# A change to a kernel

A Trainium2 kernel in raw Bass. Each change is traced through the code before it is run; then its result is given, and at the end why.

## The inputs

From the reference program:

~~~python
kernel_name = 'mk_adaln_d1_jaxref_r8_82b8c5'
_drawn_inputs = setup_inputs
def setup_inputs(seed: int=0):
    np.random.seed(seed)
    _w = jnp.asarray
    def _L0_attn_setup():
        import jax, jax.numpy as jnp
        import numpy as np
        NUM_HEADS = 16
        HEAD_DIM = 64
        NEG_INF = -1000000000.0
        def rotary_embedding(x, seq_len, head_dim):
            positions = jnp.arange(seq_len)
            dim_pairs = jnp.arange(0, head_dim, 2)
            freqs = 1.0 / 10000.0 ** (dim_pairs / head_dim)
            angles = positions[:, None] * freqs[None, :]
            cos = jnp.cos(angles)[:, None, :]
            sin = jnp.sin(angles)[:, None, :]
            x1 = x[..., ::2]
            x2 = x[..., 1::2]
            out1 = x1 * cos - x2 * sin
            out2 = x1 * sin + x2 * cos
            return jnp.stack([out1, out2], axis=-1).reshape(x.shape)
        key = jax.random.key(seed)
        k1, k2, k3 = jax.random.split(key, 3)
        batch, seq_len, embed_dim = (2, 256, 128)
        x = jax.random.normal(k1, (batch, seq_len, embed_dim), dtype=jnp.float32)
        W_qkv = jax.random.normal(k2, (embed_dim, 3 * NUM_HEADS * HEAD_DIM), dtype=jnp.float32) * 0.02
        W_out = jax.random.normal(k3, (NUM_HEADS * HEAD_DIM, embed_dim), dtype=jnp.float32) * 0.02
        return {'x': x, 'W_qkv': W_qkv, 'W_out': W_out}
    _L0_attn_in = _L0_attn_setup()
    def _L0_ffn_setup():
        import jax, jax.numpy as jnp
        import numpy as np
        B, S, H, E, K, I = (4, 256, 128, 8, 2, 512)
        GATE_EPS = 1e-06
        LN_EPS = 1e-05
        key = jax.random.key(seed)
        k0, k1, k2, k3 = jax.random.split(key, 4)
        x = jax.random.normal(k0, (B, S, H), jnp.float32)
        gate_w = jax.random.normal(k1, (E, H), jnp.float32) * np.float32(np.sqrt(2.0 / (H + E)))
        expert_bias = jnp.zeros((E,), jnp.float32)
        w_up = jax.random.normal(k2, (E, I, H), jnp.float32) * np.float32(np.sqrt(2.0 / (H + I)))
        w_down = jax.random.normal(k3, (E, H, I), jnp.float32) * np.float32(np.sqrt(2.0 / (H + I)))
        return {'x': x, 'gate_w': gate_w, 'expert_bias': expert_bias, 'w_up': w_up, 'w_down': w_down}
    _L0_ffn_in = _L0_ffn_setup()
    _L0_c = _w((lambda *s: np.random.randn(*s).astype(np.float32) * 0.05)(8, 128))
    _L0_wmod = _w((lambda *s: np.random.randn(*s).astype(np.float32) * 0.05)(128, 6 * 128) * 128 ** (-0.5))
    _d = {'L0_attn_x': _L0_attn_in['x'], 'L0_attn_W_qkv': _L0_attn_in['W_qkv'], 'L0_attn_W_out': _L0_attn_in['W_out'], 'L0_ffn_gate_w': _L0_ffn_in['gate_w'], 'L0_ffn_expert_bias': _L0_ffn_in['expert_bias'], 'L0_ffn_w_up': _L0_ffn_in['w_up'], 'L0_ffn_w_down': _L0_ffn_in['w_down'], 'L0_c': _L0_c, 'L0_wmod': _L0_wmod}
    _x0 = _d['L0_attn_x']
    _d['L0_attn_x'] = jax.random.normal(jax.random.fold_in(jax.random.key(seed), 1), (8, 512, 128), dtype=_x0.dtype)
    del _x0
    return _d
def setup_inputs(seed=0):
    import zlib
    import numpy as np
    out = dict(_drawn_inputs(seed))
    spreads = {'L0_ffn_expert_bias': (0.0, 0.1)}
    factors = {'L0_attn_W_qkv': 5.764, 'L0_attn_W_out': 6.161}
    for name, (base, spread) in spreads.items():
        noise = np.random.default_rng([zlib.crc32(name.encode()), seed]).standard_normal(out[name].shape)
        drawn = base * np.exp(spread * noise) if base else spread * noise
        out[name] = jnp.asarray(drawn.astype(out[name].dtype))
    for name, factor in factors.items():
        out[name] = (out[name] * factor).astype(out[name].dtype)
    return out
~~~

## The kernel

This version passes the check below. Parts that the changes do not touch are left out, as marked.

~~~python
from contextlib import ExitStack
import concourse.bass as bass
from concourse import mybir
F32 = mybir.dt.float32
F32R = mybir.dt.float32r
I32 = mybir.dt.int32
ACT = mybir.ActivationFunctionType
ALU = mybir.AluOpType
AX = mybir.AxisListType
P = 128
B, S, E = 8, 512, 128
NT = B * S // P
# ... lines 13 to 17 left out
NX, I = 8, 512
# ... lines 19 to 21 left out
NQ = NT // 4
GROUPS = ((0, NQ), (NQ, NT))
WH = NX * I // 2
ROW = E + 2 * NX
NTL = 2 * NT * P // S + NX - 1
REGION = B * S + S
SLOTS = NX * REGION + S
CONST = NT + P + 3 * NX + NX * NX + NTL
# ... lines 30 to 44 left out
def adaln_kernel(nc, x_in, w_qkv, w_out, gate_w, expert_bias, w_up, w_down, c_t, w_mod,
                 cos_in, sin_in, ident_in, tri_in, rank_in, const_in, out, xs, ys):
    ctx = ExitStack()
    with ctx:
        def sem(name):
            return ctx.enter_context(nc.semaphore(name))
        def sb(scope, name, shape, dt=F32):
            return scope.enter_context(nc.sbuf_tensor(name, shape, dt))
        ps = ctx.enter_context(nc.psum_tensor("ps", [P, 8, 512], F32))
        x_all = sb(ctx, "x_all", [P, NT, E])
        h_hi = sb(ctx, "h_hi", [P, NT * P], F32R)
        four = sb(ctx, "four", [P, 4, 2 * S])
        rows4 = sb(ctx, "rows4", [B, 4, E])
        ident = sb(ctx, "ident", [P, P])
        stats = sb(ctx, "stats", [P, NT, 6])
        mean = sb(ctx, "mean", [P, NT])
        rstd = sb(ctx, "rstd", [P, NT])
        tmp = sb(ctx, "tmp", [P, 4, NT])
# ... lines 63 to 67 left out
        d_fill, d_xs, s_fill, v_acc = (sem(n) for n in ("d_fill", "d_xs", "s_fill", "v_acc"))
# ... lines 69 to 160 left out
        every = sb(rt, "every", [P, P])
# ... lines 162 to 182 left out
        def columns(first_, count):
            return const[:, first_:first_ + count]
        tok2, upper = columns(0, NT), columns(NT, P)
        base0, steps, expert = (columns(NT + P + NX * i, NX) for i in range(3))
        upto = columns(NT + P + 3 * NX, NX * NX).rearrange("p (a b) -> p a b", a=NX)
        number = columns(NT + P + 3 * NX + NX * NX, NTL)
# ... lines 189 to 235 left out
        def r_norm(e, b, half):
            if half == 0:
                e.wait_ge(r_fac, b + 1)
                if due(b - 1):
                    e.wait_ge(d_xs, 16 * 2 * TB * (b - 1))
# ... lines 241 to 247 left out
        def r_features(e, b):
            e.wait_ge(r_xh, b + 1)
            for t in range(TB):
                mm = e.transpose(ps[:, BANK_R, t * P:(t + 1) * P], rows[b % 2][:, t, 0:E], ident[:])
# ... lines 252 to 259 left out
        def r_back(e, b):
            e.wait_ge(r_ht, b + 1)
            for t in range(TB):
                mm = e.transpose(ps[:, BANK_R, t * P:(t + 1) * P], ht2[:, t * P:(t + 1) * P], ident[:])
# ... lines 264 to 333 left out
        def r_tails(e, b):
# ... lines 335 to 340 left out
            if due(b - 1):
                e.wait_ge(d_xs, 16 * 2 * TB * (b - 1))
# ... lines 343 to 354 left out
        def r_places(e, b):
# ... lines 356 to 359 left out
            e.matmul(ps[:, BANK_R, NX:(TB + 1) * NX], every[:], cum[:].rearrange("p t x -> p (t x)"), start=False,
# ... lines 361 to 373 left out
        def r_slots(e, b):
# ... lines 375 to 380 left out
            if due(b - 1):
                e.wait_ge(d_xs, 16 * 2 * TB * (b - 1))
            e.tensor_copy(slots[b % 2][:].rearrange("p t k -> p k t"), at3[:]).then_inc(r_slot, 1)
        def r_scatter(e, b, first_, last):
# ... lines 385 to 388 left out
            for k in range(first_, last):
                e.indirect_dma_start(xs, bass.IndirectOffsetOnAxis(slots[b % 2][:, k // 2, k % 2:k % 2 + 1], 0),
                                     rows[b % 2][:, k // 2, :], None).then_inc(d_xs, 16)
# ... lines 392 to 465 left out
        def n_stats(e):
            tile_stats(e, NQ, NT)
            group_begin(e, s_dve, first_tick, 1, s_st, s_var)
        def n_factors(e):
            group_end(e, s_dve, first_tick, 1, s_root)
            n = slice(NQ, NT)
            e.scalar_tensor_tensor(out=minus1[:, n], in0=mean[:, n], scalar=-1.0, in1=rstd[:, n],
                                   op0=ALU.mult, op1=ALU.mult).then_inc(n_fac, 1)
        def n_rows(e, i, b, half):
            if half == 0:
                e.wait_ge(n_fac, 1)
                if due(i - 2):
                    e.wait_ge(d_xs, 16 * 2 * TB * (i - 2))
# ... lines 479 to 485 left out
        def n_turn(e, i):
            e.wait_ge(n_xh, i + 1)
            for t in range(TB):
                mm = e.transpose(ps[:, BANK_R, t * P:(t + 1) * P], rows[(i + 1) % 2][:, t, 0:E], ident[:])
# ... lines 490 to 527 left out
        h_lo = sb(att, "h_lo", [P, NT * P], F32R)
# ... lines 529 to 550 left out
        with ExitStack() as ph:
# ... lines 552 to 563 left out
            with nc.Block() as block:
                @block.sync
                def _(e):
# ... lines 567 to 584 left out
                def _(e):
                    e.dma_start(wm[:], w_mod).then_inc(d_m, 16)
                    e.dma_start(ident[:], ident_in).then_inc(d_i, 16)
# ... lines 588 to 607 left out
                def _(e):
# ... lines 609 to 616 left out
                    for b in range(B):
                        mm = e.matmul(ps[:, 4 + b // TB, b % TB * E:(b % TB + 1) * E],
                                      ident[0:B, b:b + 1].to_broadcast([B, P]), rows4[:, 0, :], start=True, stop=True)
                    mm.then_inc(s_gb, 1)
                    for b in range(FIRST):
# ... lines 622 to 625 left out
                        for t in range(TB):
                            mm = e.transpose(ps[:, b % 2, t * P:(t + 1) * P], xh[:, b % 2, t, :], ident[:])
                        mm.then_inc(s_tr, 1)
                @block.vector
                def _(e):
# ... lines 631 to 674 left out
                def _(e):
# ... lines 676 to 678 left out
                    e.memset(every[:], 1.0).then_inc(r_ones, 1)
# ... lines 680 to 685 left out
        with ExitStack() as ph:
# ... lines 687 to 773 left out
            def pe_turn_prob(e, q, u):
# ... lines 775 to 787 left out
                for unit in READ[u]:
                    for kk in range(TILES[unit // 2] + 1):
                        mm = e.transpose(ps[:, PT + at % 2, at_block * P:(at_block + 1) * P],
                                         prob[:, unit, kk * P:(kk + 1) * P], ident[:])
                        at_block += 1
                mm.then_inc(p_t, 1)
            def pe_turn_sum(e, q):
                e.wait_ge(a_rep, q.n + 1)
                e.wait_ge(v_tk, min(q.n + 3, STEPS))
                for i in range(TB):
                    mm = e.transpose(ps[:, W1, i * P:(i + 1) * P],
                                     rrep[:, i, :, :].rearrange("p j f -> p (j f)"), ident[:])
# ... lines 800 to 1033 left out
            def pool_slot(e, i, c):
                q0, _, q2 = pairs(i, c)
# ... lines 1036 to 1070 left out
            with nc.Block() as block:
                @block.sync
                def _(e):
                    all_slots(e, sp_slot)
                @block.tensor
                def _(e):
                    all_slots(e, pe_slot)
                @block.scalar
                def _(e):
# ... lines 1080 to 1084 left out
                def _(e):
# ... lines 1086 to 1089 left out
                def _(e):
# ... lines 1091 to 1099 left out
        with ExitStack() as ph:
# ... lines 1101 to 1105 left out
            y2 = plain[:, 0:NT * 2 * E].rearrange("p (n k f) -> p n k f", k=2, f=E)
            z = plain[:, NT * 2 * E:NT * 2 * E + B * S].rearrange("p (a t f) -> p a t f", a=B, f=E)
            minus = sb(ph, "minus", [P, NT])
            HALVES = 2
            NH2 = NT // HALVES
# ... lines 1111 to 1172 left out
            raw.append(hf[:].rearrange("p a t -> p (a t)"))
            raw.append(yy[:].rearrange("p a t -> p (a t)"))
            def weight(q):
                half = slice(NX // 2 * (q % 2), NX // 2 * (q % 2 + 1))
                return (raw[q].rearrange("p (x i) -> p x i", i=I), wall[:, half, 2 * (q // 2), :],
                        wall[:, half, 2 * (q // 2) + 1, :])
            def high(e, q):
                raw_, hi, lo = weight(q)
                e.wait_ge(d_e[q], 16)
                e.copy(hi, raw_).then_inc(s_whi, 1)
            def low(e, q):
                raw_, hi, lo = weight(q)
                e.wait_ge(s_whi, q + 1)
                e.tensor_tensor(lo, raw_, hi, op=ALU.subtract).then_inc(s_wlo, 1)
            def bank(e, q):
                e.wait_ge(d_e[q], 16)
                if q == 3:
                    e.wait_ge(r_base, B + 1)
                e.copy(ps[:, 4 * q - 8:4 * q - 4, :], raw[q].rearrange("p (a t) -> p a t", t=S)).then_inc(s_bank, 1)
            def low_of_bank(e, q):
                raw_, hi, lo = weight(q)
                e.wait_ge(s_whi, q + 1)
                e.wait_ge(s_bank, q - 1)
                e.tensor_tensor(lo, ps[:, 4 * q - 8:4 * q - 4, :], hi, op=ALU.subtract).then_inc(s_wlo, 1)
            def tile_table(e):
                done, tick = r_t, Count()
                full, heads, ends = (many[:, i, :] for i in range(3))
                which, before, row, col = (tiles[:, i, :] for i in range(4))
                def by_tile(a):
                    return a.unsqueeze(1).to_broadcast([P, NTL, NX])
                def by_expert(a):
                    return a.unsqueeze(2).to_broadcast([P, NTL, NX])
                e.wait_ge(r_base, B + 1)
                e.tensor_tensor(full, base[:], base0, op=ALU.subtract).then_inc(done, 1)
                e.wait_ge(done, tick.after(1))
                e.tensor_tensor(cross[:], full.unsqueeze(2).to_broadcast([P, NX, NX]),
                                steps.unsqueeze(1).to_broadcast([P, NX, NX]), op=ALU.is_gt).then_inc(done, 1)
                e.wait_ge(done, tick.after(1))
                e.tensor_reduce(heads, cross[:], AX.X, ALU.add).then_inc(done, 1)
                e.wait_ge(done, tick.after(1))
                e.tensor_tensor(cross[:], upto, heads.unsqueeze(1).to_broadcast([P, NX, NX]),
                                op=ALU.mult).then_inc(done, 1)
                e.wait_ge(done, tick.after(1))
                e.tensor_reduce(ends, cross[:], AX.X, ALU.add).then_inc(done, 1)
                e.wait_ge(done, tick.after(1))
                e.tensor_tensor(begun[:, 0], by_expert(number), by_tile(ends), op=ALU.is_ge).then_inc(done, 1)
                e.wait_ge(done, tick.after(1))
                e.tensor_tensor(begun[:, 1], begun[:, 0], by_tile(heads), op=ALU.mult).then_inc(done, 1)
                e.tensor_reduce(which, begun[:, 0], AX.X, ALU.add).then_inc(done, 1)
                e.wait_ge(done, tick.after(2))
                e.tensor_reduce(before, begun[:, 1], AX.X, ALU.add).then_inc(done, 1)
                e.tensor_scalar(col, which, NX - 1.0, None, ALU.min).then_inc(done, 1)
                e.wait_ge(done, tick.after(2))
                e.tensor_tensor(row, number, before, op=ALU.subtract).then_inc(done, 1)
                e.tensor_tensor(pick[:], by_expert(col), by_tile(expert), op=ALU.is_equal).then_inc(done, 1)
                e.tensor_scalar(table[:, 0, :], col, 4.0 * I, None, ALU.mult).then_inc(done, 1)
                e.wait_ge(done, tick.after(3))
                e.tensor_scalar(row, row, float(S), None, ALU.mult).then_inc(done, 1)
                e.tensor_scalar(which, which, float(REGION), None, ALU.mult).then_inc(done, 1)
                e.wait_ge(done, tick.after(2))
                e.tensor_tensor(row, row, which, op=ALU.add).then_inc(done, 1)
                e.wait_ge(done, tick.after(1))
                e.tensor_scalar(table[:, 1, :], row, float(NX * REGION), None, ALU.min).then_inc(v_table, 1)
            LATE = [(B, c) for c in range(4, 8)] + [(B + 1, c) for c in range(8)] + [(B + 2, c) for c in range(2)]
            NG = NTL * IC
            LAG = 3
            wt = [sb(ph, f"wt{p}", [P, 4, I], F32R) for p in range(3)]
            xg = sb(ph, "xg", [P, 3, TB, ROW])
            xt_hi = sb(ph, "xt_hi", [P, 2, S], F32R)
            xt_lo = sb(ph, "xt_lo", [P, 2, S], F32R)
            hh = sb(ph, "hh", [P, 4, S], F32R)
            hl = sb(ph, "hl", [P, 4, S], F32R)
            mine = sb(ph, "mine", [P, TB, 2, NX])
            to = sb(ph, "to", [P, 4, TB, 2])
            to_i = sb(ph, "to_i", [P, 4, TB], I32)
            gated = sb(ph, "gated", [P, TB, E])
            (p_x, p_up, p_dn, p_ty, a_xh, a_ge, a_hi, a_y, v_xl, v_hi, v_lo, v_mine, v_to, v_idx, v_y, v_g,
             d_wt0, d_wt1, d_wt2, d_xg0, d_xg1, d_xg2, d_ys0, d_ys1, d_ys2, d_ys3) = (
                sem("d_" + n) for n in (
                    "px", "up", "dn", "ty", "axh", "ge", "ahi", "ay", "vxl", "vhi", "vlo", "vmine", "vto", "vidx", "vy",
# ... lines 1253 to 1258 stand in the diff
                    e.wait_ge(v_xl, j)
                for t in range(TB):
                    mm = e.transpose(ps[:, bank_x, t * P:(t + 1) * P], xg[:, j % 3, t, 0:E], ident[:])
                mm.then_inc(p_x, 1)
            def pe_up(e, g):
                j, c = divmod(g, IC)
                if c == 0:
                    e.wait_ge(d_wt[j % 3], 16 * (j // 3 + 1))
                    e.wait_ge(v_xl, j + 1)
                if due(g - 3):
                    e.wait_ge(a_ge, g - 3)
                o, w = ps[:, g % 4, :], slice(c * P, (c + 1) * P)
                up_hi, up_lo = wt[j % 3][:, 0, w], wt[j % 3][:, 1, w]
                e.matmul(o, up_hi, xt_hi[:, j % 2, :], start=True, stop=False)
                e.matmul(o, up_hi, xt_lo[:, j % 2, :], start=False, stop=False)
                e.matmul(o, up_lo, xt_hi[:, j % 2, :], start=False, stop=True).then_inc(p_up, 1)
            def pe_down(e, g):
                j, c = divmod(g, IC)
                e.wait_ge(v_lo, g + 1)
                if c == 0 and due(j - 1):
                    e.wait_ge(a_y, j - 1)
                o, w = ps[:, bank_y + j % 2, :], slice(c * E, (c + 1) * E)
                dn_hi, dn_lo = wt[j % 3][:, 2, w], wt[j % 3][:, 3, w]
                e.matmul(o, dn_hi, hh[:, g % 4, :], start=(c == 0), stop=False)
                e.matmul(o, dn_hi, hl[:, g % 4, :], start=False, stop=False)
                e.matmul(o, dn_lo, hh[:, g % 4, :], start=False, stop=(c == IC - 1)).then_inc(p_dn, 1)
            def pe_y(e, j):
                e.wait_ge(a_y, j + 1)
                if due(j):
                    e.wait_ge(v_y, j)
                for t in range(TB):
                    mm = e.transpose(ps[:, bank_t, t * P:(t + 1) * P], yt[:, j % 2, t * P:(t + 1) * P], ident[:])
                mm.then_inc(p_ty, 1)
            def act_x(e, j):
                e.wait_ge(p_x, j + 1)
                if due(IC * (j - 1)):
                    e.wait_ge(p_up, IC * (j - 1))
                e.copy(xt_hi[:, j % 2, :], ps[:, bank_x, :]).then_inc(a_xh, 1)
            def act_y(e, j):
                e.wait_ge(p_dn, IC * (j + 1))
                if due(j - 1):
                    e.wait_ge(p_ty, j - 1)
                e.copy(yt[:, j % 2, :], ps[:, bank_y + j % 2, :]).then_inc(a_y, 1)
            def dve_x(e, j):
                e.wait_ge(a_xh, j + 1)
                e.tensor_tensor(xt_lo[:, j % 2, :], ps[:, bank_x, :], xt_hi[:, j % 2, :], op=ALU.subtract).then_inc(v_xl, 1)
            def dve_to(e, j):
                e.wait_ge(d_xg[j % 3], 16 * (j // 3 + 1))
                if due(j):
                    e.wait_ge(v_to, j)
                tail = xg[:, j % 3, :, E:ROW].rearrange("p t (x k) -> p t k x", k=2)
                e.tensor_tensor(mine[:], tail, pick[:, j, :].unsqueeze(1).unsqueeze(1).to_broadcast([P, TB, 2, NX]),
                                op=ALU.mult).then_inc(v_mine, 1)
                e.wait_ge(v_mine, j + 1)
                if due(j - 3):
                    e.wait_ge(d_ys[j % 4], 16 * TB * (j // 4))
                e.tensor_reduce(to[:, j % 4], mine[:], AX.X, ALU.add).then_inc(v_to, 1)
                e.wait_ge(v_to, j + 1)
                e.tensor_copy(to_i[:, j % 4, :], to[:, j % 4, :, 1]).then_inc(v_idx, 1)
            def dve_y(e, j):
                e.wait_ge(p_ty, j + 1)
                if due(j - 1):
                    e.wait_ge(d_ys[(j - 2) % 4], 16 * TB * ((j - 2) // 4 + 1))
                e.tensor_tensor(y4[:, j % 2], ps[:, bank_t, :].rearrange("p (t f) -> p t f", t=TB),
                                to[:, j % 4, :, 0:1].to_broadcast([P, TB, E]), op=ALU.mult).then_inc(v_y, 1)
            def over(b):
                return gb[:, b:b + 1, :].to_broadcast([P, TB, E])
            def dve_residual(e, b):
                n = slice(b * TB, (b + 1) * TB)
                if due(b):
                    e.wait_ge(v_g, 2 * b)
                e.tensor_tensor(gated[:], h_hi[:, b * S:(b + 1) * S].bitcast(F32).rearrange("p (t f) -> p t f", t=TB), over(b),
                                op=ALU.mult).then_inc(v_g, 1)
                e.wait_ge(v_g, 2 * b + 1)
                e.tensor_tensor(x_all[:, n, :], x_all[:, n, :], gated[:], op=ALU.add).then_inc(v_g, 1)
            def copy_weights(e, j, col):
                e.dma_start(wt[j % 3][:].rearrange("p k i -> p (k i)").bitcast(F32),
                            wall[:].rearrange("p x k i -> p (x k i)")[:, bass.ds(col, 4 * I)].bitcast(F32))\
                    .then_inc(d_wt[j % 3], 16)
            def mark_ends(e, first_, last):
                e.wait_ge(v_ended, 1)
                for x in range(first_, last):
                    end = e.value_load(ended[0:1, x:x + 1], min_val=x * REGION, max_val=x * REGION + B * S)
                    e.dma_start(xs[bass.ds(end, S), :].rearrange("(p t) f -> p t f", t=TB),
                                fill[:].unsqueeze(1).to_broadcast([P, TB, ROW])).then_inc(d_fill, 16)
            with nc.Block() as block:
                @block.sync
                def _(e):
                    sp_raw(e, 2)
                    sp_raw(e, 3)
                    for i, c in LATE:
                        route_sp(e, i, c)
                    mark_ends(e, 0, NX // 2)
                    e.wait_ge(v_table, 1)
                    for j in range(NTL):
                        col = e.value_load(table[0:1, 0, j:j + 1], min_val=0, max_val=(NX - 1) * 4 * I)
                        row = e.value_load(table[0:1, 1, j:j + 1], min_val=0, max_val=NX * REGION)
                        if j == 0:
                            e.wait_ge(s_wlo, 4)
                            copy_weights(e, j, col)
                            e.wait_ge(d_xs, 16 * 2 * NT)
                            e.wait_ge(d_fill, 16 * (NX + 1))
                        if due(j - 2):
                            e.wait_ge(p_x, j - 2)
                            e.wait_ge(v_idx, j - 2)
                        e.dma_start(xg[:, j % 3].rearrange("p t f -> p (t f)"),
                                    xs[bass.ds(row, S), :].rearrange("(p t) f -> p (t f)", t=TB)).then_inc(d_xg[j % 3], 16)
                        if due(j - 2):
                            e.wait_ge(p_dn, IC * (j - 2))
                        if j:
                            copy_weights(e, j, col)
                    load_results(e)
                    ov = out.rearrange("(n p) f -> p n f", p=P)
                    for b in range(B):
                        n = slice(b * TB, (b + 1) * TB)
                        e.wait_ge(v_out[b // PER], b % PER + 1)
                        e.dma_start(ov[:, n, :], x_all[:, n, :]).then_inc(d_out, 16)
                    e.wait_ge(d_out, 16 * B)
                @block.tensor
                def _(e):
                    for b in range(B):
                        mm = e.matmul(ps[:, b // TB, b % TB * E:(b % TB + 1) * E],
                                      ident[0:B, b:b + 1].to_broadcast([B, P]), rows4[:, 3, :], start=True, stop=True)
                    mm.then_inc(s_gb, 1)
# ... lines 1383 to 1390 stand in the diff
                            pe_up(e, g)
                            if g % IC == 0 and g // IC + 1 < NTL:
                                pe_x(e, g // IC + 1)
                        if 0 <= g - LAG < NG:
                            pe_down(e, g - LAG)
                        q = g - LAG - 2
                        if q >= 0 and q % IC == IC - 1:
                            pe_y(e, q // IC)
                @block.scalar
                def _(e):
                    high(e, 0)
                    high(e, 1)
                    e.wait_ge(s_gb, 1)
                    e.copy(gb[:].rearrange("p b f -> p (b f)"),
                           ps[:, 0:2, :].rearrange("p b f -> p (b f)")).then_inc(s_gbc, 1)
                    for i, c in LATE:
                        route_act_part(e, i, c, 0)
                        route_act_part(e, i, c, 1)
                        route_act(e, i, c)
                        if (i, c) == (B + 1, 0):
                            high(e, 2)
                    bank(e, 2)
                    high(e, 3)
                    bank(e, 3)
                    mark_ends(e, NX // 2, NX)
                    act_x(e, 0)
                    for g in range(NG + LAG + 2):
                        if g < NG:
                            e.wait_ge(p_up, g + 1)
                            if due(g - 3):
                                e.wait_ge(v_lo, g - 3)
                            e.activation(hf[:, g % 4, :], ps[:, g % 4, :], ACT.Gelu).then_inc(a_ge, 1)
                            if g % 2:
                                e.wait_ge(a_ge, g + 1)
                                if due(g - 3):
                                    e.wait_ge(p_dn, g - 3)
                                e.copy(hh[:, g % 4, :], hf[:, g % 4, :]).then_inc(a_hi, 1)
                            if g % IC == 1 and g // IC + 1 < NTL:
                                act_x(e, g // IC + 1)
                        q = g - LAG - 1
                        if q >= 0 and q % IC == IC - 1:
                            act_y(e, q // IC)
                    for g in range(HALVES):
                        end_norm(e, g)
                @block.vector
                def _(e):
                    for i, c in LATE:
                        if (i, c) == (B + 1, 0):
                            e.wait_ge(r_fac, B)
                            low(e, 0)
                            low(e, 1)
                        route_dve(e, i, c)
                        route_cum(e, i, c)
                        route_dve_last(e, i, c)
                    e.wait_ge(r_base, B + 1)
                    e.tensor_copy(ended[:], base[:]).then_inc(v_ended, 1)
                    low_of_bank(e, 2)
                    tile_table(e)
                    low_of_bank(e, 3)
                    e.wait_ge(s_gbc, 1)
                    e.wait_ge(d_h2, 16 * B)
                    dve_x(e, 0)
                    dve_to(e, 0)
                    for g in range(NG + LAG + 3):
                        if g < NG:
                            if due(g - 3):
                                e.wait_ge(p_dn, g - 3)
                            if g % 2:
                                e.wait_ge(a_hi, g // 2 + 1)
                            else:
                                e.wait_ge(a_ge, g + 1)
                                e.tensor_copy(hh[:, g % 4, :], hf[:, g % 4, :]).then_inc(v_hi, 1)
                                e.wait_ge(v_hi, g // 2 + 1)
                            e.tensor_tensor(hl[:, g % 4, :], hf[:, g % 4, :], hh[:, g % 4, :],
                                            op=ALU.subtract).then_inc(v_lo, 1)
                            if g % IC == 1 and g // IC + 1 < NTL:
                                dve_x(e, g // IC + 1)
                            if g % IC == 2 and g // IC + 1 < NTL:
                                dve_to(e, g // IC + 1)
                            if g % IC == 3 and g // IC < B:
# ... lines 1471 to 1490 left out
                def _(e):
# ... lines 1492 to 1502 left out
def kernel(L0_attn_x, L0_attn_W_qkv, L0_attn_W_out, L0_ffn_gate_w, L0_ffn_expert_bias, L0_ffn_w_up, L0_ffn_w_down,
# ... lines 1504 to 1517 left out
    arrays = {
# ... lines 1519 to 1530 left out
        "ident": np.eye(P, dtype=np.float32),
# ... lines 1532 to 1535 left out
    consts = [2.0 * (k[:, None] + P * np.arange(NT)[None, :]), np.triu(np.ones((P, P)), 1)]
# ... lines 1537 to 1548 left out
~~~

## The check

Each version is built for the chip and then run in the instruction-level simulator with its race detector on. The run must end, and the outputs must be finite and agree with the reference within bounds. A version can fail by a data race, a semaphore race, a deadlock, NaN or inf, wrong values, a read of memory that it has not written, or a refusal by the build. The simulator fills memory that was never written with NaN and refuses most reads of bytes that still belong to an earlier tile.

## Change 1, to the kernel above

~~~diff
--- before.py
+++ after.py
@@ -1253,6 +1253,9 @@
                     "vg", "wt0", "wt1", "wt2", "xg0", "xg1", "xg2", "ys0", "ys1", "ys2", "ys3"))
             d_wt, d_xg, d_ys = (d_wt0, d_wt1, d_wt2), (d_xg0, d_xg1, d_xg2), (d_ys0, d_ys1, d_ys2, d_ys3)
             bank_y, bank_t, bank_x = 4, 6, 7
+            def keep_busy(e, bank_, count):
+                for _ in range(count):
+                    e.matmul(ps[:, bank_, 0:P], ident[:], every[:], start=True, stop=True)
             def pe_x(e, j):
                 e.wait_ge(d_xg[j % 3], 16 * (j // 3 + 1))
                 if due(j):
@@ -1383,8 +1386,14 @@
                     for i, c in LATE:
                         spare_read(e, i, c - 1)
                         route_pe(e, i, c)
+                        if (i, c) == (B, 6):
+                            keep_busy(e, 4, 13)
+                        if (i, c) == (B + 1, 2):
+                            keep_busy(e, 5, 8)
                     e.wait_ge(s_gbc, 1)
                     e.wait_ge(s_wlo, 4)
+                    e.wait_ge(d_xs, 16 * (2 * NT - 5))
+                    keep_busy(e, 0, 22)
                     pe_x(e, 0)
                     for g in range(NG + LAG + 3):
                         if g < NG:
~~~

### Trace

1. The diff, hunk by hunk.
- Hunk 1 adds `keep_busy(e, bank_, count)`: `count` matmuls writing `ps[:, bank_, 0:P]` from `ident[:]` and `every[:]`, each with `start=True, stop=True`, with no wait and no increment.
- Hunk 2, tensor queue, inside the `LATE` loop: 13 matmuls into bank 4 after `route_pe` at `(B, 6)`, and 8 into bank 5 after `(B + 1, 2)`.
- Hunk 2, after `s_gbc` and `s_wlo`: a new `e.wait_ge(d_xs, 16 * (2 * NT - 5))`, then 22 matmuls into bank 0, ahead of `pe_x(e, 0)`.

2. Operands. `ident` is [128, 128] fp32 in SBUF, loaded by `e.dma_start(ident[:], ident_in)` in the first block. `every` is [128, 128] fp32, set by `e.memset(every[:], 1.0)` and already an operand in `r_places`. The output is 128 fp32 columns of one bank, under the 512 limit. Both are legal and written blocks earlier; the product is finite.

3. Bank 0, 22 matmuls. Earlier users: the `gb` copy reads `ps[:, 0:2, :]`, closed by `e.wait_ge(s_gbc, 1)`. `bank(e, 2)` writes `ps[:, 0:4, :]` (4·2−8 = 0) and `low_of_bank(e, 2)` reads it and gives the third `s_wlo` increment; `low_of_bank(e, 3)` gives the fourth. `e.wait_ge(s_wlo, 4)` stands before the new matmuls, so banks 0 to 3 are free. The next writer is `pe_up(e, 0)` into `g % 4 = 0` with `start=True`. The Trainium skill, PSUM page, states that matmuls start and finish in program order, so the filler is overwritten before `p_up` reaches 1 and the Gelu reads.

4. Banks 4 and 5 against `bank(e, 3)`. With q = 3 the scalar engine copies into `ps[:, 4:8, :]`, and `low_of_bank(e, 3)` reads those banks as weight data. Can the filler land together with that copy, or after it? The copy waits on `d_e[3]` and on `e.wait_ge(r_base, B + 1)`, that is 9. `LATE` runs (8,4)…(8,7), (9,0)…(9,7), (10,0), (10,1), 14 slots. The fillers sit after (8,6) and (9,2), leaving 11 and 7 slots. The `r_base` wait exists only for q = 3, the range that routing's PSUM use must clear first, and `tile_table` and the `ended` copy treat `r_base` = 9 as the final `base`. `r_places` holds the matmul `every[:]` by `cum` into `BANK_R`, the per-batch counts. If the last batch's `r_places` falls in a slot after (9,2), its completion follows both fillers by matmul order, and `r_base` = 9 orders the scalar copy after them. `bank(e, 3)` also follows all of the scalar engine's `route_act` steps in its queue. The slot assignment in `route_pe` and the increments of `r_base` are left out.

5. Banks 4 and 5 against routing during `LATE`. `BANK_R` is not printed, and `spare_read` is left out. The printed routing matmuls and transposes all target the single bank `BANK_R`. `bank(e, 2)` writes banks 0 to 3 with no `r_base` wait, which points to `BANK_R` lying in 4 to 7; its value among these is not shown. No printed line of this block reads bank 4 or 5 before `bank(e, 3)`. Users from the attention phase belong to an earlier `nc.Block()`. The printed lines show no collision here.

6. The new `d_xs` wait. NT = 8·512/128 = 32, so the value is 16·59 = 944. The total is 2·TB = 8 scatters per batch times 8 batches = 64, matching `e.wait_ge(d_xs, 16 * 2 * NT)` = 1024. Deadlock? The scatters depend on routing work that precedes this wait on the tensor queue, and `pe_x(e, 0)` already depends through `d_xg` on the sync queue's wait for 1024. So 944 is always reached.

7. Is 944 a value that different increments can meet? The existing waits are `16 * 2 * TB * (b - 1)`, multiples of 128: 128, 256, … 896, 1024. Each is a batch boundary: `r_slots` for batch b waits for 128·(b−1) before writing `slots[b % 2]`. The value 944 = 896 + 48 lies inside the last batch: three of its eight scatters, `.then_inc(d_xs, 16)` each, in `for k in range(first_, last)`. The printed loop has no wait between scatters; lines 385 to 388 hold its opening waits and are left out. The Trainium skill, DMA page, states that each DMA's 16 comes as separate +1 writes from engines finishing independently, and that with several DMAs in flight on one semaphore a count can be filled by later DMAs' early completions. So 48 can be made by any three of the eight, or by parts of all eight, and batch 6's may still mix in. The wait guards no data (step 3 closes bank 0 without it), yet it is a wait that different increments satisfy.

8. Weighing. Operands, bank 0 and deadlock close on printed lines. The fillers in banks 4 and 5 race only if unprinted slot order leaves them unordered with `bank(e, 3)`; `e.wait_ge(r_base, B + 1)` probably closes that. The wait at 944 is off every batch boundary on each schedule, unless the unseen opening waits of `r_scatter` fence the last five scatters. The forecast is a semaphore race on `d_xs`, with a pass as the main alternative.

Verdict before the run: it fails with a semaphore race (chance of passing: 36 in 100).

### Result

The version failed with a semaphore race.

~~~text
SemaphoreRace: PE (I-15551) waits for semaphore $110 d_xs >= 944, which can be met by Pool (I-18325) (incremented it to 784), Pool (I-18328) (incremented it to 800), Pool (I-18331) (incremented it to 816), Pool (I-18334) (incremented it to 832), Pool (I-18337) (incremented it to 848), Pool (I-18340) (incremented it to 864), Pool (I-18343) (incremented it to 880), Pool (I-18346) (incremented it to 896), Pool (I-18352) (incremented it to 912), Pool (I-18355) (incremented it to 928), Pool (I-18358) (incremented it to 944) and also by Pool (I-18340) (incremented it to 864), Pool (I-18343) (incremented it to 880), Pool (I-18346) (incremented it to 896), Pool (I-18352) (incremented it to 912), Pool (I-18355) (incremented it to 928), Pool (I-18358) (incremented it to 944), Pool (I-18361) (incremented it to 960), Pool (I-18364) (incremented it to 976), Pool (I-18367) (incremented it to 992), Poo
~~~

## Trying a fix

Step 7 found this: PE (I-15551), the added wait for 944, can count Pool's 784 through 944 or start at 864 and use 960, 976 and 992 before the message is cut. The repair needs a count no mixture meets; only the total, `16 * 2 * NT`, leaves no scatter over.

~~~diff
--- before.py
+++ after.py
@@ -1393,5 +1393,5 @@
                     e.wait_ge(s_gbc, 1)
                     e.wait_ge(s_wlo, 4)
-                    e.wait_ge(d_xs, 16 * (2 * NT - 5))
+                    e.wait_ge(d_xs, 16 * 2 * NT)
                     keep_busy(e, 0, 22)
                     pe_x(e, 0)
~~~

At 1024 all 64 scatters are needed, as in the sync queue's existing wait, so no other set can meet it. The 22 matmuls still precede `pe_x(e, 0)`, which already depends on that total, so no deadlock is added. Rounding down to 896 would still mix batches 6 and 7. The remaining risk is a hidden race of the fillers in banks 4 and 5, likely ordered by `r_base`. Chance of passing: 87 in 100.

The patched version passed the check.

The run confirms that with the wait at 1024 the race on `d_xs` is gone and that no second fault shows in the simulator; the patched version was not run on a chip. The patch cures the fault that the check reports; as the wait guards no data, it mends no wrong value. The fillers in bank 0 can no longer overlap any scatter, while all three `keep_busy` calls and their counts stay. The total need not be the only safe count: the message lists no increment up to 768 among those that can be exchanged, but a wait for 768 was not tried. That 896 would mix two batches was not tried either, and the ordering by `r_base` is a guess at left-out lines.

## Why change 1 failed

A wait for a count on a semaphore shared by several DMAs needs every increment it leaves uncounted to be ordered after the wait or after the increments that it counted. The Trainium skill, "DMA: Bandwidth & Descriptors", gives the chip's side: DMAs in flight on one semaphore can fill a count early. Before the change the tensor queue had no such wait here; `pe_x(e, 0)` came behind the sync queue's wait for the total, through `d_xg`. The added wait guards no data, so by the code only the checker objects (chip not run).

The trace in hindsight. Step 7 decided it. One detail of it is false: with eight batches `b` is at most 7, so the waits `16 * 2 * TB * (b - 1)` that it quotes end at 768, and 896 is not among their values. Its remark that batch 6's scatters "may still mix in" is confirmed by the message. The doubt in step 8 about the unseen opening waits of `r_scatter` is settled: they do not fence the last five. Steps 4 and 5 rested on left-out lines (`route_pe`, the `r_base` increments, `spare_read`) and a guess at `BANK_R`. The patched version keeps the fillers in banks 4 and 5, so the simulator finds no race there; that settles nothing about the chip.

To carry over. When a change adds a wait on a semaphore shared by several DMAs, even one that only paces filler work, compute its value and check that every increment beyond that count is ordered after the wait or after the increments that it counts. The full total is safe, and so is a boundary whose later increments are all ordered in one of these two ways.
